# A change to a kernel

A Trainium2 kernel in Tile for eight cores. Each change is traced through the code before it is run; then its result is given, and at the end why.

## The inputs

From the reference program:

~~~python
kernel_name = 'mk_seq_postln_d1_jaxref_r4_94e149'
~~~

The reference program's inputs, by name, type and shape, before any split over the cores:

~~~text
L0_attn_x: bfloat16 [16, 1024, 256]
L0_attn_qW: bfloat16 [4, 64, 64]
L0_attn_qb: bfloat16 [4, 64]
L0_attn_kW: bfloat16 [4, 64, 64]
L0_attn_kb: bfloat16 [4, 64]
L0_attn_vW: bfloat16 [4, 64, 64]
L0_attn_vb: bfloat16 [4, 64]
L0_attn_oW: bfloat16 [4, 64, 64]
L0_attn_ob: bfloat16 [4, 64]
L0_attn_J: bfloat16 [256]
L0_ffn_router_w: bfloat16 [16, 256]
L0_ffn_correction_bias: bfloat16 [16]
L0_ffn_gate_w: bfloat16 [16, 256, 64]
L0_ffn_up_w: bfloat16 [16, 256, 64]
L0_ffn_down_w: bfloat16 [16, 64, 256]
L0_ffn_shared_gate_w: bfloat16 [512, 256]
L0_ffn_shared_up_w: bfloat16 [512, 256]
L0_ffn_shared_down_w: bfloat16 [256, 512]
~~~

## The kernel

This version passes the check below. Parts that the changes do not touch are left out, as marked.

~~~python
import math
import numpy as np
import ml_dtypes
import concourse.bass as bass
import concourse.tile as tile
from concourse import mybir
BF = mybir.dt.bfloat16
F32 = mybir.dt.float32
I32 = mybir.dt.int32
AF = mybir.ActivationFunctionType
OP = mybir.AluOpType
AX = mybir.AxisListType
T = 1024
NB = 2
D = 256
def input_shard_spec():
    return {"L0_attn_x": (("core_a", "core_b", "hbm"), None, None)}
def _constants():
    f = np.zeros((128, 128 * (1 + 8 + 8 + 16) + 128), np.float32)
    ident = np.eye(128, dtype=np.float32)
    ns = np.zeros((128, 8, 128), np.float32)
    rb = np.zeros((128, 8, 128), np.float32)
# ... lines 23 to 42 left out
MIX = [[0, 1, 2, 3], [5, 0, 3, 6], [6, 7, 0, 1], [7, 2, 5, 0]]
BSIGN = np.array([[1, 1, 1, 1], [-1, 1, -1, 1], [-1, 1, 1, -1], [-1, -1, 1, 1]], np.float32)
def kernel(tc: tile.TileContext, ins: dict, outs: list) -> None:
    nc = tc.nc
    I = {k.replace("L0_", ""): v for k, v in ins.items()}
# ... lines 48 to 54 left out
    with ExitStack() as es:
        P1 = es.enter_context(tc.sbuf_pool(name="p1", bufs=1))
        P2 = es.enter_context(tc.sbuf_pool(name="p2", bufs=2))
        PP = es.enter_context(tc.sbuf_pool(name="pp", bufs=16))
        PB = es.enter_context(tc.tile_pool(name="big", bufs=3, space=bass.MemoryType.PSUM))
        PM = es.enter_context(tc.tile_pool(name="misc", bufs=2, space=bass.MemoryType.PSUM))
        DR = es.enter_context(tc.tile_pool(name="dram", bufs=2, space=bass.MemoryType.DRAM))
        def big():
            return PB.tile([128, 2, 512], F32, name="big")
        def misc():
            return PM.tile([128, 512], F32, name="misc")
        xtok = P1.tile([128, NB, 8, D], BF, name="xtok")
        def load_x(b, hf, eng):
            eng.dma_start(
                out=xtok[:, b, 4 * hf : 4 * hf + 4, :],
                in_=x_in[b, 512 * hf : 512 * hf + 512, :].rearrange("(n p) c -> p n c", p=128),
            )
        wst = {}
        for m in ("k", "q", "v"):
            wst[m] = P1.tile([128, 8, 64], BF, name="wst_" + m)
        bst = P1.tile([4, 4, 64], BF, name="bst")
        sgn = P1.tile([4, 4], F32, name="sgn")
        const = P1.tile([128, cb_np.shape[1]], BF, name="const")
        identf = P1.tile([128, 128], F32, name="identf")
# ... lines 79 to 100 left out
        epsc = P1.tile([128, 1], F32, name="epsc")
# ... lines 102 to 104 left out
        NSEL = const[:, o_ : o_ + 1024].rearrange("p (i m) -> p i m", i=8)
        o_ += 1024
        RBC = const[:, o_ : o_ + 1024].rearrange("p (i m) -> p i m", i=8)
        o_ += 1024
        SSEL = const[:, o_ : o_ + 128].rearrange("p (g m) -> p g m", g=4)
        o_ += 128
        SBC = const[:, o_ : o_ + 2048].rearrange("p (q g m) -> p q g m", q=4, g=4)
        wq = P1.tile([128, 2, 4, 4, 32], BF, name="wq")
        wk = P1.tile([128, 2, 4, 4, 32], BF, name="wk")
        wv = P1.tile([128, 2, 4, 64], BF, name="wv")
        nc.gpsimd.memset(wk[:], 0.0)
        nc.gpsimd.memset(wq[:], 0.0)
        bl = P1.tile([4, 2, 4, 4, 32], BF, name="bl")
        nc.vector.memset(bl[:], 0.0)
        ones4 = P1.tile([4, 128], BF, name="ones4")
        nc.vector.memset(ones4[:], 1.0)
        V = [P1.tile([128, 8, 288], BF, name="V%d" % b) for b in range(NB)]
        def build(m, dst, engs):
            nc.vector.tensor_scalar_mul(wst[m][:, 4:8, :], wst[m][:, 0:4, :], -1.0)
            n = 0
            for ci in range(4):
                h0 = 64 * (ci % 2)
                kc = ci // 2
                for co in range(4):
                    src = wst[m][h0 : h0 + 64, MIX[ci][co], :]
                    if m != "v":
                        s = src.rearrange("p (g d) -> p g d", g=4)
                        d = dst[h0 : h0 + 64, kc, :, co, 0:16]
                    else:
                        s = src
                        d = dst[h0 : h0 + 64, kc, co, :]
                    e = engs[n % len(engs)]
                    n += 1
                    if e is nc.scalar:
                        e.copy(d, s)
                    else:
                        e.tensor_copy(d, s)
# ... lines 142 to 161 left out
        bcol = P1.tile([128, 8], F32, name="bcol")
        nc.vector.tensor_copy(bcol[:], pb_[:, 0:8])
        blr = P1.tile([4, 2, 4, 64], BF, name="blr")
# ... lines 165 to 170 left out
        brow = P1.tile([128, 2, 256], F32, name="brow")
        nc.vector.tensor_copy(brow[:], pr_[:].rearrange("p (m o) -> p m o", m=2))
        xT = [P1.tile([128, 2, T], BF, name="xT%d" % b) for b in range(NB)]
        KT = [P1.tile([128, 4, T], BF, name="KT%d" % b) for b in range(NB)]
        QT = [P1.tile([128, 4, T], BF, name="QT%d" % b) for b in range(NB)]
        def xpose(b, hf, head):
            t = misc()
            tb = t[:].bitcast(BF).rearrange("p (k n) -> p k n", k=2)
            for i in range(4):
                for kc in range(2):
                    nc.tensor.transpose(
                        tb[:, kc, 128 * i : 128 * i + 128],
                        xtok[:, b, 4 * hf + i, 128 * kc : 128 * kc + 128],
                        ident,
                    )
            nc.vector.tensor_copy(xT[b][:, :, 512 * hf : 512 * hf + 512], tb)
        class Norm:
            pass
        def combo(st, i):
            g = 2 * st.gp + i // 4
            return g, "kq"[(i // 2) % 2], i % 2
        def norm_begin(b, gp, head):
            st = Norm()
            st.b, st.gp, st.head = b, gp, head
            st.qb = P1.tile([128, 8, 512], BF, name="qb")
            st.sq = P1.tile([128, 8, 512], BF, name="sq")
            return st
        def norm_proj(st, pair):
            t = big()
            for h in range(2):
                g, m, blk = combo(st, 2 * pair + h)
                w = wk if m == "k" else wq
                for kc in range(2):
                    nc.tensor.matmul(
                        t[:, h, :],
                        lhsT=w[:, kc, g, :, :].rearrange("p c d -> p (c d)"),
                        rhs=xT[st.b][:, kc, 512 * blk : 512 * blk + 512],
                        start=(kc == 0),
                        stop=(kc == 1),
                    )
            g, m, blk = combo(st, 2 * pair)
            mi = 1 if m == "k" else 0
            col = bcol[:, 4 * mi + g : 4 * mi + g + 1]
            qv = st.qb[:, 2 * pair : 2 * pair + 2, :]
            sv = st.sq[:, 2 * pair : 2 * pair + 2, :]
            if st.head:
                nc.scalar.activation(qv, t[:], AF.Identity, bias=col)
                nc.vector.tensor_tensor(sv, qv, qv, op=OP.mult)
            else:
                nc.vector.tensor_scalar_add(qv, t[:], col)
                nc.gpsimd.tensor_tensor(sv, qv, qv, op=OP.mult)
        def newton(y, v, iters, pool, tag, last=None):
            sh = list(v.shape)
            vh = pool.tile(sh, F32, name=tag + "_vh")
            t = pool.tile(sh, F32, name=tag + "_t")
            nc.vector.tensor_scalar(
                y.bitcast(I32), v.bitcast(I32), -0.5, 1597463007.0, op0=OP.mult, op1=OP.add
            )
            nc.vector.tensor_scalar_mul(vh[:], v, -0.5)
            for k in range(iters):
                nc.vector.tensor_tensor(t[:], y, y, op=OP.mult)
                nc.vector.tensor_tensor(t[:], t[:], vh[:], op=OP.mult)
                dst = last if (last is not None and k == iters - 1) else y
                nc.vector.scalar_tensor_tensor(dst, t[:], 1.5, y, op0=OP.add, op1=OP.mult)
        def norm_sum(st):
            n2 = misc()
            for i in range(8):
                nc.tensor.matmul(n2[:], lhsT=NSEL[:, i, :], rhs=st.sq[:, i, :], start=(i == 0), stop=(i == 7))
            y = P1.tile([128, 512], F32, name="ny")
            st.r = P1.tile([128, 512], BF, name="nr")
            nc.scalar.activation(y[:], n2[:], AF.Ln, bias=epsc[:])
            nc.scalar.activation(st.r[:], y[:], AF.Exp, scale=-0.5)
        def norm_mul(st, pair):
            t = big()
            for h in range(2):
                i = 2 * pair + h
                nc.tensor.matmul(t[:, h, :], lhsT=RBC[:, i, :], rhs=st.r[:], start=True, stop=True)
            g, m, blk = combo(st, 2 * pair)
            dst = KT[st.b] if m == "k" else QT[st.b]
            nc.vector.tensor_tensor(
                dst[:, g, :],
                st.qb[:, 2 * pair : 2 * pair + 2, :].rearrange("p a n -> p (a n)"),
                t[:].rearrange("p a n -> p (a n)"),
                op=OP.mult,
            )
        def vproj(b, pr):
            t = misc()
            for h in range(2):
                st = 2 * pr + h
                for kc in range(2):
                    nc.tensor.matmul(
                        t[:, 256 * h : 256 * h + 256],
                        lhsT=xT[b][:, kc, 128 * st : 128 * st + 128],
                        rhs=wv[:, kc, :, :].rearrange("p c o -> p (c o)"),
                        start=(kc == 0),
                        stop=(kc == 1),
                    )
            for h in range(2):
                st = 2 * pr + h
                nc.vector.tensor_tensor(
                    V[b][:, st, 0:272].rearrange("p (h d) -> p h d", d=17)[:, :, 0:16],
                    t[:, 256 * h : 256 * h + 256].rearrange("p (h d) -> p h d", d=16),
                    brow[:, 0, :].rearrange("p (h d) -> p h d", d=16),
                    op=OP.add,
                )
        def norm_pieces(b, gp, head):
            ps = []
            box = {}
            def beg():
                box["s"] = norm_begin(b, gp, head)
                norm_proj(box["s"], 0)
            ps.append(beg)
            for pr in range(1, 4):
                ps.append(lambda pr=pr: norm_proj(box["s"], pr))
            ps.append(lambda: norm_sum(box["s"]))
            for pr in range(4):
                ps.append(lambda pr=pr: norm_mul(box["s"], pr))
            return ps
        def v_pieces(b):
            return [lambda pr=pr: vproj(b, pr) for pr in range(4)]
        xpose(0, 0, True)
        xpose(0, 1, True)
        for p in norm_pieces(0, 0, True):
            p()
        early = [lambda: build("v", wv, [nc.gpsimd])] + v_pieces(0) + norm_pieces(0, 1, False)
        def proj_b1():
            return (
                [lambda: xpose(1, 0, False), lambda: xpose(1, 1, False)]
                + norm_pieces(1, 0, False)
                + v_pieces(1)
                + norm_pieces(1, 1, False)
            )
        wo = P1.tile([128, 4, 256], BF, name="wo")
        wg = P1.tile([128, 2, 1536], BF, name="wg")
        wu = P1.tile([128, 2, 1536], BF, name="wu")
        wd = P1.tile([128, 12, 256], BF, name="wd")
        rw = P1.tile([128, 2, 16], F32, name="rw")
        cbias = P1.tile([128, 16], F32, name="cbias")
        def late_weights():
            ps = []
            def loads():
                nc.gpsimd.memset(wo[:], 0.0)
                ost = P1.tile([16, 4, 8, 64], BF, name="ost", tag="qb")
# ... lines 314 to 330 left out
            def p0():
                box["ost"] = loads()
                sst = P1.tile([128, 3, 4, 256], BF, name="sst", tag="sq")
# ... lines 334 to 343 left out
                rst = P1.tile([16, 256], BF, name="rst")
                nc.sync.dma_start(out=rst[:], in_=I["ffn_router_w"][:, :])
                cst = P1.tile([128, 16], BF, name="cst")
                nc.sync.dma_start(
                    out=cst[:], in_=I["ffn_correction_bias"][:].unsqueeze(0).partition_broadcast(128)
                    if False
                    else bass_bcast(I["ffn_correction_bias"], 128, 16)
                )
                box.update(sst=sst, rst=rst, cst=cst)
            ps.append(p0)
            def p1():
                ost = box["ost"]
                nc.gpsimd.tensor_scalar(ost[:, :, 4:8, :], ost[:, :, 0:4, :], -1.0, 0.0, op0=OP.mult, op1=OP.add)
                for ci in range(4):
                    for co in range(4):
                        nc.gpsimd.tensor_copy(
                            wo[32 * ci : 32 * ci + 16, :, 64 * co : 64 * co + 64], ost[:, :, MIX[ci][co], :]
                        )
                nc.gpsimd.tensor_copy(cbias[:], box["cst"][:])
            ps.append(p1)
            def tr(which, half):
                sst = box["sst"]
                t = misc()
                tb = t[:].bitcast(BF)
                if which < 2:
                    dst = (wg, wu)[which]
                    for kc in range(2):
                        for i in range(2):
                            n = 2 * half + i
                            nc.tensor.transpose(
                                tb[:, 256 * kc + 128 * i : 256 * kc + 128 * i + 128],
                                sst[:, which, n, 128 * kc : 128 * kc + 128],
                                ident,
                            )
                    nc.vector.tensor_copy(
                        dst[:, :, 1024 + 256 * half : 1024 + 256 * half + 256],
                        tb[:, 0:512].rearrange("p (k n) -> p k n", k=2),
                    )
                else:
                    src = sst[:, 2].rearrange("p a c -> p (a c)").rearrange("p (n s) -> p n s", n=2)
                    for i in range(2):
                        ch = 2 * half + i
                        for n in range(2):
                            nc.tensor.transpose(
                                tb[:, 256 * i + 128 * n : 256 * i + 128 * n + 128],
                                src[:, n, 128 * ch : 128 * ch + 128],
                                ident,
                            )
                    nc.vector.tensor_scalar_mul(
                        wd[:, 8 + 2 * half : 10 + 2 * half, :],
                        tb[:, 0:512].rearrange("p (k n) -> p k n", k=2),
                        0.5,
                    )
            for which in range(3):
                for half in range(2):
                    ps.append(lambda which=which, half=half: tr(which, half))
            def rt():
                t = misc()
                tb = t[:].bitcast(BF)
                for kc in range(2):
                    nc.tensor.transpose(
                        tb[:, 16 * kc : 16 * kc + 16], box["rst"][:, 128 * kc : 128 * kc + 128], ident[0:16, 0:16]
                    )
                nc.vector.tensor_copy(rw[:], tb[:, 0:32].rearrange("p (k e) -> p k e", k=2))
            ps.append(rt)
            return ps
        def bass_bcast(h, p, n):
            a = h[:]
            return bass.AP(tensor=a.tensor, offset=a.offset, ap=[[0, p], [1, n]])
        class Blk:
            pass
        def attn_units(b, t0, TB):
            nsc = 512 // TB
            U = 8 // nsc
            B = Blk()
            B.b, B.t0, B.TB = b, t0, TB
            B.P = {}
            B.O = P2.tile([128, 4, TB], BF, name="O")
            def unit(g, u):
                tl = [big(), big()]
                for s in range(nsc):
                    sc = nsc * u + s
                    for j in range(4):
                        nc.tensor.matmul(
                            tl[j // 2][:, j % 2, s * TB : (s + 1) * TB],
                            lhsT=KT[b][32 * j : 32 * j + 32, g, 128 * sc : 128 * sc + 128],
                            rhs=QT[b][32 * j : 32 * j + 32, g, t0 : t0 + TB],
                            start=True,
                            stop=True,
                        )
                for k in range(2):
                    p = PP.tile([128, 2, 512], BF, name="P")
                    nc.scalar.activation(p[:], tl[k][:], AF.Exp, scale=0.25)
                    B.P[(g, u, k)] = p
            def burst(g):
                av = misc()
                for sc in range(8):
                    u, s = sc // nsc, sc % nsc
                    for j in range(4):
                        h = 4 * j + g
                        nc.tensor.matmul(
                            av[32 * j : 32 * j + 32, 0:TB],
                            lhsT=V[b][:, sc, 17 * h : 17 * h + 32],
                            rhs=B.P[(g, u, j // 2)][:, j % 2, s * TB : (s + 1) * TB],
                            start=(sc == 0),
                            stop=(sc == 7),
                        )
                nc.vector.tensor_copy(B.O[:, g, :], av[:, 0:TB])
            B.units = [(g, u) for g in range(4) for u in range(U)]
            B.U = U
            B.unit, B.burst = unit, burst
            return B
        def post_pieces(B):
            b, t0, TB = B.b, B.t0, B.TB
            nq = TB // 128
            ps = []
            S = Blk()
            def sums():
# ... lines 462 to 471 left out
                S.rc = P2.tile([128, 128], BF, name="rc")
                with nc.allow_low_precision(reason="softmax denominators, used in bf16"):
                    nc.vector.reciprocal(S.rc[0 : 32 * nq, :], cs[0 : 32 * nq, 0:128])
                S.On = P1.tile([128, 4, TB], BF, name="On")
            ps.append(sums)
            def bc(g):
                t = misc()
                for q in range(nq):
                    nc.tensor.matmul(
                        t[:, 128 * q : 128 * q + 128],
                        lhsT=SBC[0 : 32 * nq, q, g, :],
                        rhs=S.rc[0 : 32 * nq, :],
                        start=True,
                        stop=True,
                    )
                nc.vector.tensor_tensor(S.On[:, g, :], B.O[:, g, :], t[:, 0:TB], op=OP.mult)
            for g in range(4):
                ps.append(lambda g=g: bc(g))
            def ln_stats(y, mv, i):
                st = P2.tile([128, 6], F32, name="bst6")
                nc.vector.bn_stats(st[:], y)
                nc.vector.bn_aggr(mv[:, i, :], st[:])
            def ln_rstd(mv, n, tag):
                v = P2.tile([128, n], F32, name=tag + "v")
                y = P2.tile([128, n], F32, name=tag + "y")
                nc.vector.tensor_scalar_add(v[:], mv[:, 0:n, 1], 1e-5)
                newton(y[:], v[:], 3, P2, tag)
                return y
            def oproj(pr):
                if pr == 0:
                    S.y = P1.tile([128, nq, 256], F32, name="y1")
                    S.mv = P2.tile([128, 4, 2], F32, name="mv1")
                n = min(2, nq)
                t = misc()
                for i in range(n):
                    tt = 2 * pr + i
                    xt = (t0 // 128) + tt
                    xb = P2.tile([128, 256], F32, name="xb")
                    nc.gpsimd.tensor_tensor(xb[:], xtok[:, b, xt, :], brow[:, 1, :], op=OP.add)
                    for g in range(4):
                        nc.tensor.matmul(
                            t[:, 256 * i : 256 * i + 256],
                            lhsT=S.On[:, g, 128 * tt : 128 * tt + 128],
                            rhs=wo[:, g, :],
                            start=(g == 0),
                            stop=(g == 3),
                        )
                    nc.vector.tensor_tensor(S.y[:, tt, :], t[:, 256 * i : 256 * i + 256], xb[:], op=OP.add)
                    ln_stats(S.y[:, tt, :], S.mv, tt)
            for pr in range(max(1, nq // 2)):
                ps.append(lambda pr=pr: oproj(pr))
            def ln1():
                S.x1 = P2.tile([128, nq, 256], F32, name="x1")
                r = ln_rstd(S.mv, nq, "l1")
                for tt in range(nq):
                    nc.vector.tensor_scalar(
                        S.x1[:, tt, :], S.y[:, tt, :], S.mv[:, tt, 0:1], r[:, tt : tt + 1],
                        op0=OP.subtract, op1=OP.mult,
                    )
            ps.append(ln1)
            FB = min(256, TB)
            for f in range(TB // FB):
                ps += ffn_pieces(S, b, t0 + f * FB, f * FB // 128, FB, ln_stats, ln_rstd)
            return ps
        blk_no = [0]
        def ffn_pieces(S, b, t0, tt0, FB, ln_stats, ln_rstd):
            nt = FB // 128
            nch = 512 // FB
            F = Blk()
            ps = []
            def xt():
                t = misc()
                for kc in range(2):
                    for i in range(nt):
                        nc.tensor.transpose(
                            t[:, FB * kc + 128 * i : FB * kc + 128 * i + 128],
                            S.x1[:, tt0 + i, 128 * kc : 128 * kc + 128],
                            identf[:],
                        )
                F.xb = P2.tile([128, 2, FB], BF, name="x1Tb")
                F.xf = P1.tile([128, 2, FB], F32, name="x1Tf")
                tv = t[:, 0 : 2 * FB].rearrange("p (k n) -> p k n", k=2)
                nc.vector.tensor_copy(F.xb[:], tv)
                nc.vector.tensor_copy(F.xf[:], tv)
                F.h = P2.tile([128, 12, FB], BF, name="h")
            ps.append(xt)
            def router():
                n = nt
                t = misc()
                for i in range(n):
                    for kc in range(2):
                        nc.tensor.matmul(
                            t[:, 16 * i : 16 * i + 16],
                            lhsT=F.xf[:, kc, 128 * i : 128 * i + 128],
                            rhs=rw[:, kc, :],
                            start=(kc == 0),
                            stop=(kc == 1),
                        )
                R = lambda nm, sh: P1.tile([128] + sh, F32, name="r_" + nm)
                G = nc.vector
                s = R("s", [n, 16])
                sb = R("sb", [n, 16])
                nc.scalar.activation(s[:].rearrange("p n e -> p (n e)"), t[:, 0 : 16 * n], AF.Exp, scale=-1.0)
                G.tensor_scalar_add(s[:], s[:], 1.0)
                G.reciprocal(s[:], s[:])
# ... lines 577 to 619 left out
                G.tensor_scalar_mul(ws[:], ws[:], 0.5)
                G.tensor_tensor(s[:], s[:], ws[:].unsqueeze(2).to_broadcast([128, n, 16]), op=OP.mult)
                t2 = misc()
                for i in range(n):
                    nc.tensor.transpose(t2[0:16, 128 * i : 128 * i + 128], s[:, i, :], identf[:])
                ct = P2.tile([16, FB], BF, name="ct")
                G.tensor_copy(ct[:], t2[0:16, 0:FB])
                cd = DR.tile([16, 256], BF, name="cd")
                nc.sync.dma_start(out=cd[:, 0:FB], in_=ct[:])
                F.cb = P1.tile([128, 8, FB], BF, name="cb")
                a = cd[:, 0:FB]
                for e1 in range(2):
                    nc.sync.dma_start(
                        out=F.cb[64 * e1 : 64 * e1 + 64, :, :],
                        in_=bass.AP(
                            tensor=a.tensor, offset=a.offset + 256 * e1, ap=[[0, 64], [512, 8], [1, FB]]
                        ),
                    )
            ps.append(router)
            def chunk(c0):
                t = big()
                for half, w in ((0, wg), (1, wu)):
                    for i in range(nch):
                        c = c0 + i
                        for kc in range(2):
                            nc.tensor.matmul(
                                t[:, half, FB * i : FB * i + FB],
                                lhsT=w[:, kc, 128 * c : 128 * c + 128],
                                rhs=F.xb[:, kc, :],
                                start=(kc == 0),
                                stop=(kc == 1),
                            )
                th = P2.tile([128, 512], F32, name="th")
                a = P2.tile([128, 512], F32, name="a")
                nc.scalar.activation(th[:], t[:, 0, :], AF.Tanh, scale=0.5)
                nc.vector.scalar_tensor_tensor(a[:], th[:], 1.0, t[:, 0, :], op0=OP.add, op1=OP.mult)
                hv = F.h[:, c0 : c0 + nch, :].rearrange("p c n -> p (c n)")
                nc.vector.tensor_tensor(hv, a[:], t[:, 1, :], op=OP.mult)
                if c0 < 8:
                    nc.gpsimd.tensor_tensor(
                        hv, hv, F.cb[:, c0 : c0 + nch, :].rearrange("p c n -> p (c n)"), op=OP.mult
                    )
            for c0 in list(range(8, 12, nch)) + list(range(0, 8, nch)):
                ps.append(lambda c0=c0: chunk(c0))
            def down():
                t = misc()
                F.y = P1.tile([128, 2, 256], F32, name="y2")
                F.mv = P2.tile([128, 2, 2], F32, name="mv2")
                order = list(range(8, 12)) + list(range(8))
                for i in range(nt):
                    for n, c in enumerate(order):
                        nc.tensor.matmul(
                            t[:, 256 * i : 256 * i + 256],
                            lhsT=F.h[:, c, 128 * i : 128 * i + 128],
                            rhs=wd[:, c, :],
                            start=(n == 0),
                            stop=(n == 11),
                        )
                    nc.vector.tensor_tensor(
                        F.y[:, i, :], t[:, 256 * i : 256 * i + 256], S.x1[:, tt0 + i, :], op=OP.add
                    )
                    ln_stats(F.y[:, i, :], F.mv, i)
            ps.append(down)
            def fin():
                r = ln_rstd(F.mv, nt, "l2")
                o = P2.tile([128, nt, 256], BF, name="o")
                for i in range(nt):
                    nc.vector.tensor_scalar(
                        o[:, i, :], F.y[:, i, :], F.mv[:, i, 0:1], r[:, i : i + 1],
                        op0=OP.subtract, op1=OP.mult,
                    )
                every = DR.tile([128, 8, nt * 256], BF, name="every")
                with tc.collective(replica_groups=[list(range(8))], shared_outs=[every[:]], sems=1) as cc:
                    (recv,) = cc.sems
                    inc = cc.remote_dma_broadcast_einops(
                        every[:], o[:].rearrange("p n c -> p (n c)"), remote_sem=recv, repeat="R p f -> S p R f"
                    )
                    cc.wait_inc(recv, 16, acquire=[every[:]])
                dst = out[:, :, :].rearrange("(r b) t c -> b r t c", b=2)[b]
                for i in range(nt):
                    nc.sync.dma_start(
                        out=dst[:, t0 + 128 * i : t0 + 128 * i + 128, :].rearrange("r p c -> p r c"),
                        in_=every[:].rearrange("p r (n c) -> p r n c", n=nt)[:, :, i, :],
                    )
            ps.append(fin)
            return ps
        tri = P1.tile([128, 4, 4], F32, name="tri")
        nc.gpsimd.memset(tri[:], 0.0)
        for i in range(1, 4):
            nc.gpsimd.memset(tri[:, i, 0:i], 1.0)
        blocks = [(b, t0, 256) for b in range(NB) for t0 in range(0, T, 256)]
        carry = None
        pend = early + late_weights()
        slow = proj_b1()
        for bi, (b, t0, TB) in enumerate(blocks):
            B = attn_units(b, t0, TB)
            n = len(B.units)
            for k, (g, u) in enumerate(B.units):
                B.unit(g, u)
                if u == min(1, B.U - 1):
                    if g > 0:
                        B.burst(g - 1)
                    elif carry is not None:
                        carry.burst(3)
                        pend = post_pieces(carry)
                        carry = None
                if carry is not None:
                    continue
                left = n - k - 1
                if bi == 0 and len(pend) > 7:
                    left = max(1, left - n // 2)
                for _ in range(math.ceil(len(pend) / max(1, left))):
                    if pend:
                        pend.pop(0)()
                if bi in (1, 2, 3) and slow:
                    for _ in range(math.ceil(len(slow) / max(1, (3 - bi) * n + n - k - 2))):
                        if slow:
                            slow.pop(0)()
            assert not pend and not (bi == 3 and slow)
            carry = B
        carry.burst(3)
        for p in pend + post_pieces(carry):
            p()
~~~

## The check

Each version is built for the chip and then run in the instruction-level simulator with its race detector on. The run must end, and the outputs must be finite and agree with the reference within bounds. A version can fail by a data race, a semaphore race, a deadlock, NaN or inf, wrong values, a read of memory that it has not written, or a refusal by the build. The simulator fills memory that was never written with NaN and refuses most reads of bytes that still belong to an earlier tile. Tile gives a tile its slot at its first write; tiles of one tag take their slots in the order in which the code first writes them, while other ready work may be reordered; a deadlock over slots is found when the kernel is built.

## Change 1, to the kernel above

~~~diff
--- before.py
+++ after.py
@@ -55,7 +55,7 @@
     with ExitStack() as es:
         P1 = es.enter_context(tc.sbuf_pool(name="p1", bufs=1))
         P2 = es.enter_context(tc.sbuf_pool(name="p2", bufs=2))
-        PP = es.enter_context(tc.sbuf_pool(name="pp", bufs=16))
+        PP = es.enter_context(tc.sbuf_pool(name="pp", bufs=17))
         PB = es.enter_context(tc.tile_pool(name="big", bufs=3, space=bass.MemoryType.PSUM))
         PM = es.enter_context(tc.tile_pool(name="misc", bufs=2, space=bass.MemoryType.PSUM))
         DR = es.enter_context(tc.tile_pool(name="dram", bufs=2, space=bass.MemoryType.DRAM))
@@ -195,29 +195,27 @@
             st.qb = P1.tile([128, 8, 512], BF, name="qb")
             st.sq = P1.tile([128, 8, 512], BF, name="sq")
             return st
-        def norm_proj(st, pair):
-            t = big()
-            for h in range(2):
-                g, m, blk = combo(st, 2 * pair + h)
-                w = wk if m == "k" else wq
-                for kc in range(2):
-                    nc.tensor.matmul(
-                        t[:, h, :],
-                        lhsT=w[:, kc, g, :, :].rearrange("p c d -> p (c d)"),
-                        rhs=xT[st.b][:, kc, 512 * blk : 512 * blk + 512],
-                        start=(kc == 0),
-                        stop=(kc == 1),
-                    )
-            g, m, blk = combo(st, 2 * pair)
+        def norm_proj(st, i):
+            t = big()[:, 0, :] if st.head else misc()[:]
+            g, m, blk = combo(st, i)
+            w = wk if m == "k" else wq
+            for kc in range(2):
+                nc.tensor.matmul(
+                    t,
+                    lhsT=w[:, kc, g, :, :].rearrange("p c d -> p (c d)"),
+                    rhs=xT[st.b][:, kc, 512 * blk : 512 * blk + 512],
+                    start=(kc == 0),
+                    stop=(kc == 1),
+                )
             mi = 1 if m == "k" else 0
             col = bcol[:, 4 * mi + g : 4 * mi + g + 1]
-            qv = st.qb[:, 2 * pair : 2 * pair + 2, :]
-            sv = st.sq[:, 2 * pair : 2 * pair + 2, :]
+            qv = st.qb[:, i, :]
+            sv = st.sq[:, i, :]
             if st.head:
-                nc.scalar.activation(qv, t[:], AF.Identity, bias=col)
+                nc.scalar.activation(qv, t, AF.Identity, bias=col)
                 nc.vector.tensor_tensor(sv, qv, qv, op=OP.mult)
             else:
-                nc.vector.tensor_scalar_add(qv, t[:], col)
+                nc.vector.tensor_scalar_add(qv, t, col)
                 nc.gpsimd.tensor_tensor(sv, qv, qv, op=OP.mult)
         def newton(y, v, iters, pool, tag, last=None):
             sh = list(v.shape)
@@ -236,23 +234,20 @@
             n2 = misc()
             for i in range(8):
                 nc.tensor.matmul(n2[:], lhsT=NSEL[:, i, :], rhs=st.sq[:, i, :], start=(i == 0), stop=(i == 7))
+            st.n2 = n2
+            if st.head:
+                norm_act(st)
+        def norm_act(st):
             y = P1.tile([128, 512], F32, name="ny")
             st.r = P1.tile([128, 512], BF, name="nr")
-            nc.scalar.activation(y[:], n2[:], AF.Ln, bias=epsc[:])
+            nc.scalar.activation(y[:], st.n2[:], AF.Ln, bias=epsc[:])
             nc.scalar.activation(st.r[:], y[:], AF.Exp, scale=-0.5)
-        def norm_mul(st, pair):
-            t = big()
-            for h in range(2):
-                i = 2 * pair + h
-                nc.tensor.matmul(t[:, h, :], lhsT=RBC[:, i, :], rhs=st.r[:], start=True, stop=True)
-            g, m, blk = combo(st, 2 * pair)
+        def norm_mul(st, i):
+            t = big()[:, 0, :] if st.head else misc()[:]
+            nc.tensor.matmul(t, lhsT=RBC[:, i, :], rhs=st.r[:], start=True, stop=True)
+            g, m, blk = combo(st, i)
             dst = KT[st.b] if m == "k" else QT[st.b]
-            nc.vector.tensor_tensor(
-                dst[:, g, :],
-                st.qb[:, 2 * pair : 2 * pair + 2, :].rearrange("p a n -> p (a n)"),
-                t[:].rearrange("p a n -> p (a n)"),
-                op=OP.mult,
-            )
+            nc.vector.tensor_tensor(dst[:, g, 512 * blk : 512 * blk + 512], st.qb[:, i, :], t, op=OP.mult)
         def vproj(b, pr):
             t = misc()
             for h in range(2):
@@ -279,23 +274,26 @@
             def beg():
                 box["s"] = norm_begin(b, gp, head)
                 norm_proj(box["s"], 0)
-            ps.append(beg)
-            for pr in range(1, 4):
-                ps.append(lambda pr=pr: norm_proj(box["s"], pr))
-            ps.append(lambda: norm_sum(box["s"]))
-            for pr in range(4):
-                ps.append(lambda pr=pr: norm_mul(box["s"], pr))
+            ps.append((beg, 0.53, 0))
+            for i in range(1, 8):
+                ps.append((lambda i=i: norm_proj(box["s"], i), 0.53, 0 if i < 7 else 2))
+            ps.append((lambda: norm_sum(box["s"]), 2.1, 1 if not head else 1))
+            if not head:
+                ps.append((lambda: norm_act(box["s"]), 0.0, 1))
+            for i in range(8):
+                ps.append((lambda i=i: norm_mul(box["s"], i), 0.27, 0))
             return ps
         def v_pieces(b):
-            return [lambda pr=pr: vproj(b, pr) for pr in range(4)]
+            return [(lambda pr=pr: vproj(b, pr), 0.53, 0) for pr in range(4)]
         xpose(0, 0, True)
         xpose(0, 1, True)
         for p in norm_pieces(0, 0, True):
-            p()
-        early = [lambda: build("v", wv, [nc.gpsimd])] + v_pieces(0) + norm_pieces(0, 1, False)
+            p[0]()
+        build("v", wv, [nc.gpsimd])
+        early = v_pieces(0) + norm_pieces(0, 1, False)
         def proj_b1():
             return (
-                [lambda: xpose(1, 0, False), lambda: xpose(1, 1, False)]
+                [(lambda: xpose(1, 0, False), 0.6, 0), (lambda: xpose(1, 1, False), 0.6, 1)]
                 + norm_pieces(1, 0, False)
                 + v_pieces(1)
                 + norm_pieces(1, 1, False)
@@ -304,7 +302,7 @@
         wg = P1.tile([128, 2, 1536], BF, name="wg")
         wu = P1.tile([128, 2, 1536], BF, name="wu")
         wd = P1.tile([128, 12, 256], BF, name="wd")
-        rw = P1.tile([128, 2, 16], F32, name="rw")
+        rw = P1.tile([128, 2, 16], BF, name="rw")
         cbias = P1.tile([128, 16], F32, name="cbias")
         def late_weights():
             ps = []
@@ -350,7 +348,7 @@
                     else bass_bcast(I["ffn_correction_bias"], 128, 16)
                 )
                 box.update(sst=sst, rst=rst, cst=cst)
-            ps.append(p0)
+            ps.append((p0, 0.0, 4))
             def p1():
                 ost = box["ost"]
                 nc.gpsimd.tensor_scalar(ost[:, :, 4:8, :], ost[:, :, 0:4, :], -1.0, 0.0, op0=OP.mult, op1=OP.add)
@@ -360,7 +358,7 @@
                             wo[32 * ci : 32 * ci + 16, :, 64 * co : 64 * co + 64], ost[:, :, MIX[ci][co], :]
                         )
                 nc.gpsimd.tensor_copy(cbias[:], box["cst"][:])
-            ps.append(p1)
+            ps.append((p1, 0.0, 0))
             def tr(which, half):
                 sst = box["sst"]
                 t = misc()
@@ -396,7 +394,7 @@
                     )
             for which in range(3):
                 for half in range(2):
-                    ps.append(lambda which=which, half=half: tr(which, half))
+                    ps.append((lambda which=which, half=half: tr(which, half), 0.35, 0))
             def rt():
                 t = misc()
                 tb = t[:].bitcast(BF)
@@ -405,7 +403,7 @@
                         tb[:, 16 * kc : 16 * kc + 16], box["rst"][:, 128 * kc : 128 * kc + 128], ident[0:16, 0:16]
                     )
                 nc.vector.tensor_copy(rw[:], tb[:, 0:32].rearrange("p (k e) -> p k e", k=2))
-            ps.append(rt)
+            ps.append((rt, 0.2, 0))
             return ps
         def bass_bcast(h, p, n):
             a = h[:]
@@ -419,7 +417,7 @@
             B.b, B.t0, B.TB = b, t0, TB
             B.P = {}
             B.O = P2.tile([128, 4, TB], BF, name="O")
-            def unit(g, u):
+            def scores(g, u):
                 tl = [big(), big()]
                 for s in range(nsc):
                     sc = nsc * u + s
@@ -431,6 +429,8 @@
                             start=True,
                             stop=True,
                         )
+                return tl
+            def exps(g, u, tl):
                 for k in range(2):
                     p = PP.tile([128, 2, 512], BF, name="P")
                     nc.scalar.activation(p[:], tl[k][:], AF.Exp, scale=0.25)
@@ -451,7 +451,7 @@
                 nc.vector.tensor_copy(B.O[:, g, :], av[:, 0:TB])
             B.units = [(g, u) for g in range(4) for u in range(U)]
             B.U = U
-            B.unit, B.burst = unit, burst
+            B.scores, B.exps, B.burst = scores, exps, burst
             return B
         def post_pieces(B):
             b, t0, TB = B.b, B.t0, B.TB
@@ -469,24 +469,31 @@
                             start=(g == 0),
                             stop=(g == 3),
                         )
-                S.rc = P2.tile([128, 128], BF, name="rc")
+                S.rc = rcs[B.no % 2]
                 with nc.allow_low_precision(reason="softmax denominators, used in bf16"):
                     nc.vector.reciprocal(S.rc[0 : 32 * nq, :], cs[0 : 32 * nq, 0:128])
                 S.On = P1.tile([128, 4, TB], BF, name="On")
-            ps.append(sums)
-            def bc(g):
+            ps.append((sums, 0.5, 1))
+            def bc(gs):
                 t = misc()
-                for q in range(nq):
-                    nc.tensor.matmul(
-                        t[:, 128 * q : 128 * q + 128],
-                        lhsT=SBC[0 : 32 * nq, q, g, :],
-                        rhs=S.rc[0 : 32 * nq, :],
-                        start=True,
-                        stop=True,
-                    )
-                nc.vector.tensor_tensor(S.On[:, g, :], B.O[:, g, :], t[:, 0:TB], op=OP.mult)
-            for g in range(4):
-                ps.append(lambda g=g: bc(g))
+                for n, g in enumerate(gs):
+                    for q in range(nq):
+                        nc.tensor.matmul(
+                            t[:, TB * n + 128 * q : TB * n + 128 * q + 128],
+                            lhsT=SBC[:, q, g, :],
+                            rhs=S.rc[:, :],
+                            start=True,
+                            stop=True,
+                        )
+                nc.vector.tensor_tensor(
+                    S.On[:, gs[0] : gs[-1] + 1, :],
+                    B.O[:, gs[0] : gs[-1] + 1, :],
+                    t[:, 0 : TB * len(gs)].rearrange("p (g n) -> p g n", g=len(gs)),
+                    op=OP.mult,
+                )
+            per = 512 // TB
+            for g0 in range(0, 4, per):
+                ps.append((lambda g0=g0: bc(list(range(g0, min(4, g0 + per)))), 0.3, 0 if g0 + per < 4 else 2))
             def ln_stats(y, mv, i):
                 st = P2.tile([128, 6], F32, name="bst6")
                 nc.vector.bn_stats(st[:], y)
@@ -519,7 +526,7 @@
                     nc.vector.tensor_tensor(S.y[:, tt, :], t[:, 256 * i : 256 * i + 256], xb[:], op=OP.add)
                     ln_stats(S.y[:, tt, :], S.mv, tt)
             for pr in range(max(1, nq // 2)):
-                ps.append(lambda pr=pr: oproj(pr))
+                ps.append((lambda pr=pr: oproj(pr), 1.05, 0))
             def ln1():
                 S.x1 = P2.tile([128, nq, 256], F32, name="x1")
                 r = ln_rstd(S.mv, nq, "l1")
@@ -528,7 +535,7 @@
                         S.x1[:, tt, :], S.y[:, tt, :], S.mv[:, tt, 0:1], r[:, tt : tt + 1],
                         op0=OP.subtract, op1=OP.mult,
                     )
-            ps.append(ln1)
+            ps.append((ln1, 0.0, 3))
             FB = min(256, TB)
             for f in range(TB // FB):
                 ps += ffn_pieces(S, b, t0 + f * FB, f * FB // 128, FB, ln_stats, ln_rstd)
@@ -549,27 +556,32 @@
                             identf[:],
                         )
                 F.xb = P2.tile([128, 2, FB], BF, name="x1Tb")
-                F.xf = P1.tile([128, 2, FB], F32, name="x1Tf")
+                F.xl = P1.tile([128, 2, FB], BF, name="x1Tl")
                 tv = t[:, 0 : 2 * FB].rearrange("p (k n) -> p k n", k=2)
                 nc.vector.tensor_copy(F.xb[:], tv)
-                nc.vector.tensor_copy(F.xf[:], tv)
+                nc.vector.tensor_tensor(F.xl[:], tv, F.xb[:], op=OP.subtract)
                 F.h = P2.tile([128, 12, FB], BF, name="h")
-            ps.append(xt)
+            ps.append((xt, 0.6, 2))
             def router():
                 n = nt
                 t = misc()
                 for i in range(n):
-                    for kc in range(2):
+                    for z in range(4):
                         nc.tensor.matmul(
                             t[:, 16 * i : 16 * i + 16],
-                            lhsT=F.xf[:, kc, 128 * i : 128 * i + 128],
-                            rhs=rw[:, kc, :],
-                            start=(kc == 0),
-                            stop=(kc == 1),
+                            lhsT=(F.xb if z < 2 else F.xl)[:, z % 2, 128 * i : 128 * i + 128],
+                            rhs=rw[:, z % 2, :],
+                            start=(z == 0),
+                            stop=(z == 3),
                         )
+                F.rt = t
+            def router_act():
+                n = nt
+                t = F.rt
                 R = lambda nm, sh: P1.tile([128] + sh, F32, name="r_" + nm)
                 G = nc.vector
-                s = R("s", [n, 16])
+                s = P2.tile([128, n, 16], F32, name="r_s")
+                F.s = s
                 sb = R("sb", [n, 16])
                 nc.scalar.activation(s[:].rearrange("p n e -> p (n e)"), t[:, 0 : 16 * n], AF.Exp, scale=-1.0)
                 G.tensor_scalar_add(s[:], s[:], 1.0)
@@ -619,6 +631,10 @@
                 G.reciprocal(ws[:], ws[:])
                 G.tensor_scalar_mul(ws[:], ws[:], 0.5)
                 G.tensor_tensor(s[:], s[:], ws[:].unsqueeze(2).to_broadcast([128, n, 16]), op=OP.mult)
+            def combine():
+                n = nt
+                s = F.s
+                G = nc.vector
                 t2 = misc()
                 for i in range(n):
                     nc.tensor.transpose(t2[0:16, 128 * i : 128 * i + 128], s[:, i, :], identf[:])
@@ -626,7 +642,7 @@
                 G.tensor_copy(ct[:], t2[0:16, 0:FB])
                 cd = DR.tile([16, 256], BF, name="cd")
                 nc.sync.dma_start(out=cd[:, 0:FB], in_=ct[:])
-                F.cb = P1.tile([128, 8, FB], BF, name="cb")
+                F.cb = P2.tile([128, 8, FB], BF, name="cb")
                 a = cd[:, 0:FB]
                 for e1 in range(2):
                     nc.sync.dma_start(
@@ -635,8 +651,7 @@
                             tensor=a.tensor, offset=a.offset + 256 * e1, ap=[[0, 64], [512, 8], [1, FB]]
                         ),
                     )
-            ps.append(router)
-            def chunk(c0):
+            def chunk_pe(c0):
                 t = big()
                 for half, w in ((0, wg), (1, wu)):
                     for i in range(nch):
@@ -649,37 +664,52 @@
                                 start=(kc == 0),
                                 stop=(kc == 1),
                             )
+                F.t = t
+            def chunk_act(c0):
+                t = F.t
                 th = P2.tile([128, 512], F32, name="th")
                 a = P2.tile([128, 512], F32, name="a")
                 nc.scalar.activation(th[:], t[:, 0, :], AF.Tanh, scale=0.5)
                 nc.vector.scalar_tensor_tensor(a[:], th[:], 1.0, t[:, 0, :], op0=OP.add, op1=OP.mult)
                 hv = F.h[:, c0 : c0 + nch, :].rearrange("p c n -> p (c n)")
                 nc.vector.tensor_tensor(hv, a[:], t[:, 1, :], op=OP.mult)
-                if c0 < 8:
-                    nc.gpsimd.tensor_tensor(
-                        hv, hv, F.cb[:, c0 : c0 + nch, :].rearrange("p c n -> p (c n)"), op=OP.mult
-                    )
-            for c0 in list(range(8, 12, nch)) + list(range(0, 8, nch)):
-                ps.append(lambda c0=c0: chunk(c0))
-            def down():
-                t = misc()
-                F.y = P1.tile([128, 2, 256], F32, name="y2")
-                F.mv = P2.tile([128, 2, 2], F32, name="mv2")
-                order = list(range(8, 12)) + list(range(8))
-                for i in range(nt):
-                    for n, c in enumerate(order):
-                        nc.tensor.matmul(
-                            t[:, 256 * i : 256 * i + 256],
-                            lhsT=F.h[:, c, 128 * i : 128 * i + 128],
-                            rhs=wd[:, c, :],
-                            start=(n == 0),
-                            stop=(n == 11),
-                        )
-                    nc.vector.tensor_tensor(
-                        F.y[:, i, :], t[:, 256 * i : 256 * i + 256], S.x1[:, tt0 + i, :], op=OP.add
-                    )
+            def scale(c0):
+                hv = F.h[:, c0 : c0 + nch, :].rearrange("p c n -> p (c n)")
+                nc.gpsimd.tensor_tensor(
+                    hv, hv, F.cb[:, c0 : c0 + nch, :].rearrange("p c n -> p (c n)"), op=OP.mult
+                )
+            order = list(range(8, 12, nch)) + list(range(0, 8, nch))
+            ps.append((router, 0.3, 1))
+            ps.append((router_act, 0.0, 0))
+            for n_, c0 in enumerate(order):
+                ps.append((lambda c0=c0: chunk_pe(c0), 1.15, 1))
+                ps.append((lambda c0=c0: chunk_act(c0), 0.0, 0))
+                if n_ == min(3, len(order) - 1):
+                    ps.append((combine, 0.3, 0))
+            for c0 in range(0, 8, nch):
+                ps.append((lambda c0=c0: scale(c0), 0.0, 0 if c0 + nch < 8 else 2))
+            def down(i, part):
+                if i == 0 and part == 0:
+                    F.y = P1.tile([128, 2, 256], F32, name="y2")
+                    F.mv = P2.tile([128, 2, 2], F32, name="mv2")
+                if part == 0:
+                    F.dt = misc()
+                t = F.dt
+                ch = list(range(8, 12)) + list(range(8))
+                for n in range(6 * part, 6 * part + 6):
+                    nc.tensor.matmul(
+                        t[:, 0:256],
+                        lhsT=F.h[:, ch[n], 128 * i : 128 * i + 128],
+                        rhs=wd[:, ch[n], :],
+                        start=(n == 0),
+                        stop=(n == 11),
+                    )
+                if part == 1:
+                    nc.vector.tensor_tensor(F.y[:, i, :], t[:, 0:256], S.x1[:, tt0 + i, :], op=OP.add)
                     ln_stats(F.y[:, i, :], F.mv, i)
-            ps.append(down)
+            for i in range(nt):
+                for part in range(2):
+                    ps.append((lambda i=i, part=part: down(i, part), 0.8, 0))
             def fin():
                 r = ln_rstd(F.mv, nt, "l2")
                 o = P2.tile([128, nt, 256], BF, name="o")
@@ -701,42 +731,72 @@
                         out=dst[:, t0 + 128 * i : t0 + 128 * i + 128, :].rearrange("r p c -> p r c"),
                         in_=every[:].rearrange("p r (n c) -> p r n c", n=nt)[:, :, i, :],
                     )
-            ps.append(fin)
+            ps.append((fin, 0.0, 0))
             return ps
+        rcs = [P1.tile([128, 128], BF, name="rc%d" % i) for i in range(2)]
+        for t_ in rcs:
+            nc.gpsimd.memset(t_[:], 1.0)
         tri = P1.tile([128, 4, 4], F32, name="tri")
         nc.gpsimd.memset(tri[:], 0.0)
         for i in range(1, 4):
             nc.gpsimd.memset(tri[:, i, 0:i], 1.0)
         blocks = [(b, t0, 256) for b in range(NB) for t0 in range(0, T, 256)]
-        carry = None
-        pend = early + late_weights()
-        slow = proj_b1()
-        for bi, (b, t0, TB) in enumerate(blocks):
+        steps = []
+        for no, (b, t0, TB) in enumerate(blocks):
             B = attn_units(b, t0, TB)
-            n = len(B.units)
-            for k, (g, u) in enumerate(B.units):
-                B.unit(g, u)
-                if u == min(1, B.U - 1):
-                    if g > 0:
-                        B.burst(g - 1)
-                    elif carry is not None:
-                        carry.burst(3)
-                        pend = post_pieces(carry)
-                        carry = None
-                if carry is not None:
-                    continue
-                left = n - k - 1
-                if bi == 0 and len(pend) > 7:
-                    left = max(1, left - n // 2)
-                for _ in range(math.ceil(len(pend) / max(1, left))):
-                    if pend:
-                        pend.pop(0)()
-                if bi in (1, 2, 3) and slow:
-                    for _ in range(math.ceil(len(slow) / max(1, (3 - bi) * n + n - k - 2))):
-                        if slow:
-                            slow.pop(0)()
-            assert not pend and not (bi == 3 and slow)
-            carry = B
-        carry.burst(3)
-        for p in pend + post_pieces(carry):
-            p()
+            B.no = no
+            steps += [(B, g, u) for (g, u) in B.units]
+        late = late_weights()
+        chains = [[0, early]]
+        slow = [14, proj_b1()]
+        bursts = []
+        slow_end = next(k for k, st in enumerate(steps) if st[0].b == 1) - 3
+        def run(now, budget):
+            for due, fn in list(bursts):
+                if now >= due:
+                    fn()
+                    budget -= 1.2
+                    bursts.remove((due, fn))
+            for ch in chains:
+                while ch[1] and ch[0] <= now and (ch[1][0][1] <= budget or budget >= 1.3):
+                    fn, cost, gap = ch[1].pop(0)
+                    fn()
+                    budget -= cost
+                    ch[0] = now + gap
+            while chains and not chains[0][1]:
+                chains.pop(0)
+            return budget
+        with tc.manual_schedule(engines={mybir.EngineType.PE, mybir.EngineType.Activation}):
+            nxt = steps[0][0].scores(*steps[0][1:])
+            for k, (B, g, u) in enumerate(steps):
+                cur = nxt
+                if k + 1 < len(steps):
+                    n = steps[k + 1]
+                    if n[2] == 0 and n[1] == 2 and n[0].no == 0:
+                        while early:
+                            early.pop(0)[0]()
+                        chains.append([k, late])
+                    if n[0].b == 1 and steps[k][0].b == 0:
+                        while slow[1]:
+                            slow[1].pop(0)[0]()
+                    nxt = n[0].scores(*n[1:])
+                B.exps(g, u, cur)
+                if u == B.U - 1:
+                    def go(B=B, g=g):
+                        B.burst(g)
+                        if g == 3:
+                            while late:
+                                late.pop(0)[0]()
+                            chains.append([0, post_pieces(B)])
+                            chains[-1][0] = k + 1
+                    bursts.append((k + 2, go))
+                left = run(k, 1.35)
+                while not late and slow[1] and slow[0] <= k and (left > 0.3 or len(slow[1]) > 1.5 * (slow_end - k)):
+                    fn, cost, gap = slow[1].pop(0)
+                    fn()
+                    left -= cost
+                    slow[0] = k + gap
+            k += 1
+            while bursts or any(c[1] for c in chains):
+                run(k, 100.0)
+                k += 1
~~~

### Trace

1. The diff in order.
 - PP goes from 16 to 17 slots of 2 KiB.
 - `norm_proj` and `norm_mul` work on one [128,512] piece: one bank of `big` in the head, otherwise `misc`.
 - `norm_sum` splits off `norm_act`, so its `misc` tile `n2` lives between pieces.
 - Pieces become (fn, cost, gap); `build("v")` moves ahead.
 - `rw` becomes bf16; `unit` splits into `scores` and `exps`.
 - `rc` becomes two fixed tiles `rcs`; `bc` handles two g at K=128.
 - `x1Tf` becomes a bf16 remainder `x1Tl`; the router uses four matmuls and splits into `router`, `router_act`, `combine`; `r_s` and `cb` move to P2.
 - `chunk` splits into `chunk_pe`, `chunk_act`, `scale`; `down` splits into (i, part), with `F.dt` in `misc`.
 - The driver becomes `chains`, `slow`, `bursts` and `run`, under `manual_schedule` for PE and Activation.

2. Projection pieces. For i=0..7, `combo` gives g=2gp+i//4, m="kq"[(i//2)%2], blk=i%2. Piece i=3 writes QT[:, 2gp, 512:1024], and i=7 writes QT[:, 2gp+1, 512:1024]. All eight (g, m, blk) triples occur once, so `dst[:, g, 512 * blk : 512 * blk + 512]` covers KT and QT. `norm_act` is defined before any call to `norm_sum`.

3. Do the K rows added to `bc` hold defined data? `nc.gpsimd.memset(t_[:], 1.0)` fills all 128 rows of both rcs; the reciprocal rewrites rows 0:64 (nq=2). Rows 64:128 stay 1.0, finite, against SBC rows for q=0,1. `_constants` is partly left out; those rows are expected to be zero, since the fourfold q axis serves 32-row groups. `B.no` is set before any `post_pieces`. Output columns for n=1, q=1 are 384:512, within the bank.

4. Router precision: `F.xl = tv - F.xb` keeps the bf16 rounding remainder, and both parts multiply rw in fp32 accumulation. rw was copied from a bf16 transpose, so it loses nothing. The VectorE subtract has one PSUM input and one SBUF input, which is legal. Groups for i=0 and i=1 run one after the other in one bank: the second `start` clears bits, not data, as the Trainium skill's PSUM page states, and group 0 is complete by then.

5. `big` has 3 slots. At step k, `scores(k+1)` asks for two while cur holds two. Its first tile takes the free slot; its second waits for `exps(k)` [0]. That is on Activation and needs only scores(k), earlier on PE, so no cycle arises. With a chunk live, nxt holds 2 and chunk 1; scores(k+2) waits for the two Exps of k+1, which precede `chunk_act` on Activation and need nothing later on PE. `chunk_act` stands right behind its `chunk_pe` in the chain, so it always reads `F.t` before the next `chunk_pe` overwrites the name.

6. P: U=4, so g fills 8 tiles at steps 4g..4g+3. The burst is due two steps later, after two more units: 12 live, at most 14 with the next. 17 suffice.

7. Early pieces by hand. run(0): v0, v1; run(1): v2, v3. Pieces of norm 1 follow: steps 2, 3, 4 take two each, step 5 holds burst 0 (budget 0.15), step 6 takes the last two. At k=7 the next step is g=2, so the forced drain does sum, act and eight muls before scores(2,0). V[0] is written before burst 0. `late` starts at 7: p0, then p1 at 11, and it ends at 12; its ost/sst take qb/sq after norm 1.

8. Can `misc` (2 slots) deadlock? A third request on PE is fatal if both holders are released only by work after it on PE, or by an Activation op behind an Exp whose scores are after it. The risky holders are n2, router's t and `F.dt`.

9. Slow and chains from 14. xposes at 14; projections end at 20 (gap to 22). At 22, oproj leaves just over 0.3, so norm_sum runs; norm_act runs at 23. No burst lies between. muls run at 24–27, v from 27 to 35. Second norm: projections 39–47. norm_sum runs at 51 and norm_act at 52. The router of block 1 takes the other slot at 52, and burst at 53 follows norm_act. F.dt of block 0 lives 42–43 and 44–46; the burst at 45 has the other slot, as no n2 is live. The remaining muls are pushed out at 56–61 by the length rule, before the forced drain at 63.

10. Steady state: step 66 has down(0,0) and block 2's router, so both slots are held. In 67 `down(0,1)` comes first, needs no new slot, and frees F.dt; router_act follows exps(67), whose scores were issued in step 66. The third request, sums, comes after. F.dt over the burst at 69 leaves one slot. The pattern repeats with period 16. In the final drain (budget 100) the two parts of each down run back to back and router_act keeps its gap of 1.

11. Do pool slots lag? O of block 2 is first written at 37, and block 0's bc ended at 19. O of block 3 at 53: block 1's bc was at 39. Block 4 at 69: bc at 51. Block 5 at 85: bc by 70. x1 for block 3 is written at 76, and block 1's fin is at 70. h and cb follow the same one-block lag. On, y1 and y2 have readers traced before the next writer. `go` reads k when called, so a new chain starts one step later; it is never empty of its sums.

12. Does space hold? Visible P1 bytes come to about 130,100 plus small r_ tiles (near 1 KiB, partly left out). P2 is about 22.3 KB twice, 44,600. PP is 17×2048=34,816. That makes near 211,000 of about 212,992. The growth is mainly PP 2048, cb 4096, less 1024 for x1Tl. The total cannot be formed exactly because tiles are left out; it is tight, yet no printed line exceeds the limit.

13. combine comes after the fourth chunk_act, and all `scale` pieces come after the last, so cb is written before its read in code order; the downs follow with gap 2. `F.s` is finished in router_act before combine transposes it. down(i, part) spans ch[0:6] then ch[6:12], with start at n=0 and stop at n=11: one complete group per tile, in its own bank.

14. Weighing: no fault follows from the printed lines. The riskiest access is `misc` held across pieces under in-order PE and Activation; `ps.append((router, 0.3, 1))` with the zero-cost router_act, and down(0,1) ahead of the next request, close it. Remaining risk is the tight SBUF total and how the manual schedule treats slot waits. A pass is forecast.

Verdict before the run: it passes the check (chance of passing: 73 in 100).

### Result

The version passed the check.

## Why change 1 passed

A near version deadlocked:

~~~text
concourse.bass_interp.DeadlockException: Deadlock detected!
Tile xb_2098 (needed by I-2099, InstTensorTensor from kernel.py::517) is waiting for a slot of tag 'xb' (without tag= or offset=, a tile's tag is its name) of pool 'p2' (bufs=2); all of that tag's slots are held by xb_1157, xb_1167.
Tile sq_458 (needed by I-463, InstTensorTensor from kernel.py::219) is waiting for a slot of tag 'sq' (without tag= or offset=, a tile's tag is its name) of pool 'p1' (bufs=1); all of that tag's slots are held by sst_435.
If the tiles on a line above must be live at the same time, raise bufs= for their tag or give some of them another tag.
[cut]
~~~

From that version to this one:

~~~diff
--- before.py
+++ after.py
@@ -747,6 +747,7 @@
             B.no = no
             steps += [(B, g, u) for (g, u) in B.units]
-        chains = [[0, early], [1, late_weights()], [0, []]]
-        slow = [8, proj_b1()]
+        late = late_weights()
+        chains = [[0, early]]
+        slow = [14, proj_b1()]
         bursts = []
         slow_end = next(k for k, st in enumerate(steps) if st[0].b == 1) - 3
@@ -775,4 +776,5 @@
                         while early:
                             early.pop(0)[0]()
+                        chains.append([k, late])
                     if n[0].b == 1 and steps[k][0].b == 0:
                         while slow[1]:
@@ -784,9 +786,11 @@
                         B.burst(g)
                         if g == 3:
+                            while late:
+                                late.pop(0)[0]()
                             chains.append([0, post_pieces(B)])
                             chains[-1][0] = k + 1
                     bursts.append((k + 2, go))
                 left = run(k, 1.35)
-                while slow[1] and slow[0] <= k and (left > 0.3 or len(slow[1]) > 1.5 * (slow_end - k)):
+                while not late and slow[1] and slow[0] <= k and (left > 0.3 or len(slow[1]) > 1.5 * (slow_end - k)):
                     fn, cost, gap = slow[1].pop(0)
                     fn()
~~~

The passing kernel could most easily have broken at tag `sq` of pool p1, which has one slot shared by the norms' `sq` and `sst` (`tag="sq"`). A tile keeps the slot until its last reader has run; for `sst` that is a `tr` transpose on PE.

The near version put `late_weights()` in a chain due at step 1. By the printed costs, step 1 runs v2 and v3, then the zero-cost `p0`, so `sst` is written before norm (0,1). The norm's projections run at steps 2, 3, 4 and 6; no `tr` fits step 5 (0.15 left) or 6 (0.29 against 0.35). The drain at 7 then issues `norm_sum` ahead of every `tr`. On ordered PE, `norm_sum` waits for `sq`, `sq` for the slot, and the slot for the later `tr`s.

The message names this holder: sq_458 waits, sst_435 holds. That sq_458 is norm (0,1)'s is likely, from the ids and this recount. xb_2098 is likely a consequence: `oproj`'s matmuls sit behind the stuck PE.

Here `chains.append([k, late])` stands after the drain of `early`, and `while not late and slow[1]` keeps `proj_b1` behind the last `tr`. The deciding rule comes from the code's tags and the message's slot account.

On a chip. No chip run of this version is shown, and a pass in the simulator leaves that open.

The trace in hindsight. The forecast was right. Step 7 decided it: with `early` drained at 7, `late` starting there and ending at 12, "its ost/sst take qb/sq after norm 1". Step 9's start of `slow` at 14 closes the other side, though `not late` was never quoted as the guard. Step 14 ranked the two `misc` slots as riskiest; the near run met the one-slot `sq` tag.

The result settles two doubts for the build and simulator: the SBUF total in step 12 fits, and the manual schedule's slot waits resolve. Step 3 rested on the left-out `_constants` for zero SBC rows; the pass shows only that the values agree within bounds. Step 12 also lacked tiles in left-out lines.

To carry over. When pieces move between interleaved chains under a manual engine order, list every one-slot tag shared by tiles of different chains, and check that the last reader of each holder is issued before anything on that engine that depends on the next tile.
